# A change to a kernel

A Trainium2 kernel in raw Bass. Each change is traced through the code before it is run; then its result is given, and at the end why.

## The inputs

From the reference program:

~~~python
kernel_name = 'mk_adaln_d2_jaxref_r8_ca90e5'
~~~

The reference program's inputs, by name, type and shape:

~~~text
L0_attn_hidden_states: float32 [8, 256, 128]
L0_attn_Wq: float32 [128, 128]
L0_attn_bq: float32 [128]
L0_attn_Wv: float32 [128, 128]
L0_attn_bv: float32 [128]
L0_attn_anomaly_matrix: float32 [128, 128]
L0_ffn_router_w: float32 [128, 8]
L0_ffn_router_b: float32 [8]
L0_ffn_sw1: float32 [128, 256]
L0_ffn_sb1: float32 [256]
L0_ffn_sw2: float32 [256, 128]
L0_ffn_sb2: float32 [128]
L0_ffn_rw1: float32 [8, 128, 256]
L0_ffn_rb1: float32 [8, 256]
L0_ffn_rw2: float32 [8, 256, 128]
L0_ffn_rb2: float32 [8, 128]
L0_c: float32 [8, 128]
L0_wmod: float32 [128, 768]
L1_attn_Wq: float32 [128, 128]
L1_attn_bq: float32 [128]
L1_attn_Wk: float32 [128, 128]
L1_attn_bk: float32 [128]
L1_attn_Wv: float32 [128, 128]
L1_attn_bv: float32 [128]
L1_attn_temperature: float32 [16, 1, 1]
L1_ffn_gate_w: float32 [8, 128]
L1_ffn_w_gate: float32 [8, 128, 176]
L1_ffn_w_up: float32 [8, 128, 176]
L1_ffn_w_down: float32 [8, 176, 128]
L1_ffn_sw_gate: float32 [128, 176]
L1_ffn_sw_up: float32 [128, 176]
L1_ffn_sw_down: float32 [176, 128]
L1_ffn_shared_gate_w: float32 [1, 128]
L1_c: float32 [8, 128]
L1_wmod: float32 [128, 768]
~~~

## The kernel

This version passes the check below. Parts that the changes do not touch are left out, as marked.

~~~python
from contextlib import ExitStack
import concourse.bass as bass
from concourse import mybir
D = 128
B, S = 8, 256
TOK = B * S
NT = TOK // D
TPB = S // D
NP = B // 2
TPP = NT // NP
PT = TOK // NP
E = 8
# ... lines 13 to 18 left out
HEADS, DH = 16, 8
HPG = 4
NG = B * HEADS // HPG
GPB = HEADS // HPG
# ... lines 23 to 26 left out
STEPS0 = (E + 1) * C0
EPS = 1e-5
def two_block_adaln(nc, a, out, scratch):
    fp32, fp32r = mybir.dt.float32, mybir.dt.float32r
    bf16, u32 = mybir.dt.bfloat16, mybir.dt.uint32
    ACT, ALU, AX = mybir.ActivationFunctionType, mybir.AluOpType, mybir.AxisListType
    with ExitStack() as ctx:
        def sb(name, shape, dt=fp32):
            return ctx.enter_context(nc.sbuf_tensor(name, shape, dt))
        def sem(name):
            return ctx.enter_context(nc.semaphore(name))
        X = sb("X", [128, NT, D])
        SC = sb("SC", [128, NT, D])
        AO = SC
        XT = sb("XT", [128, TOK])
# ... lines 42 to 49 stand in the diff
            PR = sb_early("PR", [128, NT, S])
            PRT = sb_early("PRT", [128, B, TPB, S])
            tqT = sb_early("tqT", [128, TOK])
            V = sb_early("V", [128, NT, D])
            w0q = sb_early("w0q", [128, D]); w0v = sb_early("w0v", [128, D]); w0a = sb_early("w0a", [128, D])
            b0v = sb_early("b0v", [128, D])
            mrow0 = sb_early("mrow0", [128, B, D])
        EX = sb("EX", [128, 3, HPG, 2 * S])
        VS = sb("VS", [128, 2, GPP, S], fp32r)
        KS = sb("KS", [128, 2, GPP, S], fp32r)
        selstage = PRT[:, 2:B, :, :].rearrange("p b j q -> p (b j q)")[:, 0:E * D + FP]
        HH = tqT
        ident = sb("ident", [128, 128])
        identb = sb("identb", [128, 128], bf16)
# ... lines 64 to 77 stand in the diff
        b0q = sb("b0q", [128, 1])
        rw0 = sb("rw0", [128, E]); rb0 = sb("rb0", [128, E])
        ub0 = sb("ub0", [128, E + 1, C0]); sb2 = sb("sb2", [128, 1])
        db0 = tmp[0:3 * E, 2, 0:D]; dbr = tmp[0:3 * E, 2, D:2 * D]
        dbp = sb("dbp", [3 * E, 3, D], bf16)
# ... lines 83 to 86 left out
        WH = sb("WH", [128, 3 * FP], fp32r)
        WL = sb("WL", [128, 3 * FP], fp32r)
# ... lines 89 to 109 stand in the diff
        tif = sb("tif", [128, RP, 2]); tden = sb("tden", [128, RP]); trc = sb("trc", [128, RP])
        tw = sb("tw", [128, RP, 2]); oh = sb("oh", [128, RP, 2, E])
# ... lines 112 to 116 left out
        kvs = sb("kvs", [128, KVR, 4, D], fp32r)
        nm1 = sb("nm1", [128, 4, HPG, 2]); Z1 = sb("Z1", [128, 4, HPG, 2])
# ... lines 119 to 129 stand in the diff
                 "y_sb", "z_ps", "z_read", "g_ps", "u_ps", "gact_ready", "u_read",
                 "q1_ps", "q1_sb", "kv_ps",
                 "kvs_ready", "s1_ps", "nm1_ready", "e1_ready", "rz_ready", "qs_ready", "c1_ps",
                 "o1_ready", "gated", "x1_ready", "v_step", "pool_const"]
# ... lines 134 to 136 left out
        ld_x = [sem(f"ld_x{p}") for p in range(NP)]
        kv_out = [sem(f"kv_out{r}") for r in range(KVR)]
        kv_in = [sem(f"kv_in{p}") for p in range(NP)]
        ao_out = [sem(f"ao_out{b}") for b in range(B)]
        ao_in = [sem(f"ao_in{b}") for b in range(B)]
        stored = sem("stored")
        block = ctx.enter_context(nc.Block())
        def per_partition(v, n):
            return v.rearrange("(p n) -> p n", n=n)
        def tiles(p):
            return range(TPP * p, TPP * p + TPP)
        def half(p):
            return slice(TPP * (p % 2), TPP * (p % 2) + TPP)
        def summed(n):
# ... lines 151 to 171 stand in the diff
            load(rb0[:, :], a["L0_ffn_router_b"].partition_broadcast(128), "ld_b")
            load(ub0[:, :, :], a["ub0T"].rearrange("p (e c) -> p e c", c=C0), "ld_b")
            load(sb2[:, :], per_partition(a["L0_ffn_sb2"], 1), "ld_b")
            for n in range(3):
                load(db0[E * n:E * n + E, :], a["L0_ffn_rb2"], "ld_b")
            load(w0q[:, :], a["WqT0"], "ld_w0")
            load(w0v[:, :], a["WvT0"], "ld_w0")
            load(w0a[:, :], a["L0_attn_anomaly_matrix"], "ld_w0")
            load(b0q[:, :], per_partition(a["L0_attn_bq"], 1), "ld_w0")
            load(b0v[:, :], a["L0_attn_bv"].partition_broadcast(128), "ld_w0")
            load(rw0[:, :], a["L0_ffn_router_w"], "ld_w0")
            load(b1v[:, :], a["L1_attn_bv"].partition_broadcast(128), "ld_w0")
            ups = stage0[:, 0:STEPS0 * D].rearrange("p (e h) -> p e h", e=E + 1)
            downs = stage0[:, STEPS0 * D:].rearrange("p (e c d) -> p e c d", e=E + 1, c=C0)
            load(ups[:, 0:E, :], a["L0_ffn_rw1"].rearrange("e d h -> d e h"), "ld_f0")
# ... lines 187 to 218 left out
            def kv_load(p, stored_pairs):
                for r in range(KVR):
                    sp.wait_ge(kv_out[r], 16 * TPP * stored_pairs // KVR)
# ... lines 222 to 230 left out
            def attention_out(b):
                sp.wait_ge(s["o1_ready"], GPB * (b + 1))
                for j in range(HPG):
                    dst = scratch["ao"][b * S:(b + 1) * S, :].rearrange(
                        "(g j d h) c -> j d g (h c)", j=HPG, d=DH, h=2)[j]
                    sp.dma_start(dst, O[32 * j:32 * j + DH, b % 2, :, :]).then_inc(ao_out[b], 16)
# ... lines 237 to 256 left out
            attention_out(B - 2)
            attention_out(B - 1)
            for p in range(NP):
                sp.wait_ge(s["z_read"], NP + p + 1)
                sp.dma_start(out.rearrange("(t p) d -> p t d", p=128)[:, TPP * p:TPP * p + TPP, :],
                             X[:, TPP * p:TPP * p + TPP, :]).then_inc(stored, 16)
            sp.wait_ge(stored, 16 * NP)
        @block.gpsimd
        def _(pool):
            nc.gpsimd.memset(mhalf[:, :], -0.5).then_inc(s["pool_const"], 1)
            nc.gpsimd.memset(phalf[:, :], 0.5).then_inc(s["pool_const"], 1)
            nc.gpsimd.memset(ones[:, :], 1.0).then_inc(s["pool_const"], 1)
            pool.wait_ge(s["pool_const"], 3)
            def root(k, p):
                pool.wait_ge(s[f"ve_ready{k}"], p + 1)
# ... lines 272 to 291 stand in the diff
                nc.gpsimd.tensor_tensor(XL[:, p % 2, :], XT[:, cols(p)], XH[:, p % 2, :].bitcast(fp32), ALU.subtract
                                        ).then_inc(s["xl_ready"], 1)
            def low_part(u, source):
                pool.wait_ge(s["high_ready"], u + 1)
                if u >= 3:
                    pool.wait_ge(s["down_done"], u - 2)
# ... lines 298 to 304 stand in the diff
                if p + 1 < NP and i == 5:
                    low_input(0, p + 1)
                if p >= 1 and i == 8:
                    root(2, p - 1)
                if p + 2 < NP and i == 15:
                    root(1, p + 2)
            def clear(w):
                if w == 0:
                    pool.wait_ge(s["down_done"], summed(NP))
                    pool.wait_ge(s["low_ready"], NP * STEPS0)
# ... lines 315 to 340 left out
            def attention_residual(b):
# ... lines 342 to 347 left out
                nc.gpsimd.tensor_tensor(X[:, ts, :], X[:, ts, :], AO[:, ts, :], ALU.add).then_inc(s["x1_ready"], 1)
# ... lines 349 to 378 left out
        def _(dve):
            v = nc.vector
            step = [0]
            def link(ins):
                step[0] += 1
                ins.then_inc(s["v_step"], 1)
                dve.wait_ge(s["v_step"], step[0])
            def guard(dst, gate, tmp):
                v.tensor_scalar(tmp, gate, 0.0, 2.0, ALU.is_ge, ALU.mult)
                link(v.scalar_tensor_tensor(out=gate, in0=gate, scalar=-1.0, in1=gate, op0=ALU.mult, op1=ALU.max))
                link(v.tensor_scalar(gate, gate, 0.25, None, ALU.max))
                return v.scalar_tensor_tensor(out=dst, in0=tmp, scalar=-1.0, in1=gate,
                                              op0=ALU.add, op1=ALU.mult)
            def pair(p):
# ... lines 393 to 398 stand in the diff
                    last = v.bn_stats(st[:, t, :], X[:, t, :])
                link(last)
                for t in ts:
                    last = v.bn_aggr(mv[:, k, t, :], st[:, t, :])
                link(last)
                if half == 0:
                    return
                v.tensor_scalar(ve[:, k, pair(p)], mv[:, k, pair(p), 1], EPS, None, ALU.add
                                ).then_inc(s[f"ve_ready{k}"], 1)
            def ln_apply(k, p, half=None):
                dve.wait_ge(s[f"rstd_ready{k}"], p + 1)
                if k >= 1:
                    dve.wait_ge(s[f"xt_ps{k - 1}"], p + 1)
                for t in {None: tiles(p), 0: tiles(p)[0:2], 1: tiles(p)[2:4]}[half]:
                    last = v.tensor_scalar(SC[:, t, :], X[:, t, :], mv[:, k, t, 0:1],
                                           rstd[:, k, t:t + 1], ALU.subtract, ALU.mult)
                if half != 0:
                    last.then_inc(s[f"xn_ready{k}"], 1)
            def router_logits(l, p):
                n, n9, ts = NP * l + p, E + l, half(p)
                dve.wait_ge(s["r_ps"], n + 1)
                R = P[:, MISC, 0:TPP * n9].rearrange("p (t e) -> p t e", e=n9)
                if l == 0:
                    link(v.tensor_tensor(lg[:, ts, 0:E], R, rb0[:, :].unsqueeze(1).broadcast_to([128, TPP, E]), ALU.add))
                else:
                    link(v.tensor_copy(lg[:, ts, :], R))
                link(v.reduce_max(nmr[:, ts], lg[:, ts, 0:E], AX.X))
                if l == 1:
                    v.tensor_scalar(ld[:, ts, E], lg[:, ts, E], -1.0, None, ALU.mult)
                v.tensor_tensor(ld[:, ts, 0:E], lg[:, ts, 0:E],
                                nmr[:, ts].unsqueeze(2).broadcast_to([128, TPP, E]), ALU.subtract
                                ).then_inc(s["rd_ready"], 1)
            def router_weights(l, p, part):
# ... lines 432 to 462 left out
                if part == 3:
                    link(v.tensor_tensor(res[:, ts, 0:n9], W[:, ts, 0:n9], WP[:, ts, 0:n9], ALU.subtract))
                    link(v.tensor_copy(WP[:, ts, n9:2 * n9], res[:, ts, 0:n9]))
                    v.tensor_tensor(WP[:, ts, 2 * n9:3 * n9], res[:, ts, 0:n9], WP[:, ts, n9:2 * n9],
                                    ALU.subtract).then_inc(s["w_ready"], 1)
# ... lines 468 to 478 left out
            def add_experts(l, p):
                n = NP * l + p
                dve.wait_ge(s["z_ps"], n + 1)
                v.tensor_tensor(X[:, pair(p), :], X[:, pair(p), :],
                                P[:, MISC, :].rearrange("p (t d) -> p t d", d=D), ALU.add
                                ).then_inc(s["z_read"], 1)
                dve.wait_ge(s["z_read"], n + 1)
            def kv(*ts):
                for t in ts:
# ... lines 488 to 491 left out
                    ps = P[:, MISC, (t % 2) * 2 * D:(t % 2) * 2 * D + 2 * D]
                    v.tensor_tensor(kvf[:, t % 2, 0, :], ps[:, 0:D], b1v[:, :], ALU.add)
                    link(v.scalar_tensor_tensor(out=kvf[:, t % 2, 1, :], in0=ps[:, D:2 * D],
                                                scalar=temp[:, t % 2:t % 2 + 1], in1=b1kt[:, t % 2, :],
                                                op0=ALU.mult, op1=ALU.add))
                    link(v.tensor_copy(kvs[:, t % KVR, 0:4:2, :], kvf[:, t % 2, :, :]))
# ... lines 498 to 593 stand in the diff
                p, i = divmod(u, STEPS0)
                if i < E * C0:
# ... lines 596 to 599 left out
                    v.tensor_tensor(hidf[:, u % 2, :], act_out[:, u % 3, :], P[:, bank_bc(p * E + i // C0), :],
                                    ALU.mult).then_inc(s["bc_read"], 1)
                if p + 1 < NP:
                    if i == 7:
                        router_logits(0, p + 1)
# ... lines 605 to 610 left out
                if p >= 1:
# ... lines 612 to 619 left out
                    if i == 14 and p == 1:
                        dve.wait_ge(s["ld_w1"], 16 * N_LD["ld_w1"])
# ... lines 622 to 629 left out
            def maxima(g, h):
                bank = bank_s1(g, 2 * h)
                dve.wait_ge(s["s1_ps"], HPG * g + 2 * h + 2)
                v.tensor_reduce(nm1[:, g % 4, 2 * h:2 * h + 2, :],
                                P[:, bank:bank + 2, :].rearrange("p j (h s) -> p (j h) s", h=2),
                                AX.X, ALU.max, negate=True).then_inc(s["nm1_ready"], 1)
# ... lines 636 to 640 left out
            def outputs(g):
# ... lines 642 to 645 left out
                v.tensor_copy(O[:, b % 2, g % GPB, :], P[:, BANK_C1, 0:S]).then_inc(s["o1_ready"], 1)
# ... lines 647 to 681 left out
            for n in range(NP * C1):
# ... lines 683 to 691 left out
                v.tensor_tensor(hidf[:, n % 2, :], gu[:, n % 2, :], P[:, bank_bc(n), :],
                                ALU.mult).then_inc(s["bc_read"], 1)
                if p in (1, 2):
# ... lines 695 to 698 left out
                    if i in (1, 2):
                        ln_apply(3, p + 1, i - 1)
                if p in (0, 1) and i in (10, 11):
                    ln_stats(3, p + 2, i - 10)
# ... lines 703 to 708 left out
            add_experts(1, NP - 1)
        @block.scalar
# ... lines 711 to 719 stand in the diff
                    b = 2 * p + h
                    last = sc.activation(XT[:, b * S:(b + 1) * S], P[:, bank_xt0[p], h * S:(h + 1) * S],
                                         ACT.Identity, bias=mcol[:, 0, 0, b:b + 1], scale=mcol[:, 0, 1, b:b + 1])
                last.then_inc(s["hh_ready"], 1)
                act.wait_ge(s["hh_ready"], 2 * p + 1)
                sc.activation(HH[:, cols(p)], XT[:, cols(p)], ACT.Square).then_inc(s["hh_ready"], 1)
# ... lines 726 to 751 stand in the diff
                for h in range(2):
                    b = 2 * p + h
                    last = sc.activation(XT[:, b * S:(b + 1) * S], P[:, MISC, h * S:(h + 1) * S], ACT.Identity,
                                         bias=mcol[:, l, m, b:b + 1], scale=mcol[:, l, m + 1, b:b + 1])
                last.then_inc(s[f"xt_sb{k}"], 1)
            def high_input(l, p):
# ... lines 758 to 760 left out
                sc.activation(XH[:, p % 2, :], XT[:, cols(p)], ACT.Copy).then_inc(s["xh_ready"], 1)
            def router_exp(l, p):
                act.wait_ge(s["rd_ready"], NP * l + p + 1)
                sc.activation(ex[:, half(p), 0:E + l], ld[:, half(p), 0:E + l], ACT.Exp).then_inc(s["rex_ready"], 1)
# ... lines 765 to 769 left out
            def queries_out(p):
                act.wait_ge(s["q1_ps"], p + 1)
                sc.activation(qT[:, cols(p)], P[:, MISC, :], ACT.Identity, bias=b1q[:, :]).then_inc(s["q1_sb"], 1)
            def high_part(u, source):
                if u >= 3:
                    act.wait_ge(s["down_done"], u - 2)
                sc.activation(hidh[:, u % 3, :], source, ACT.Copy).then_inc(s["high_ready"], 1)
# ... lines 777 to 780 left out
            act.wait_ge(s["ld_b"], 16 * N_LD["ld_b"])
            act.wait_ge(s["ld_w1"], 16 * N_LD["ld_w1"])
# ... lines 783 to 790 left out
            for u in range(NP * STEPS0):
# ... lines 792 to 799 left out
                sc.activation(act_out[:, u % 3, :], P[:, bank_up(u), :], ACT.Gelu,
                              bias=ub0[:, i // C0, i % C0:i % C0 + 1]).then_inc(s["act_ready"], 1)
# ... lines 802 to 846 left out
            for n in range(NP * C1):
# ... lines 848 to 853 left out
                sc.activation(act_out[:, n % 3, :], P[:, bank_g(n), :], ACT.Silu).then_inc(s["gact_ready"], 1)
# ... lines 855 to 867 left out
        def _(pe):
            mm = nc.tensor.matmul
            reader = {}
            def claim(bank, who, value):
                if bank in reader:
                    pe.wait_ge(*reader[bank])
                reader[bank] = (s[who], value)
            def split_mm(bank, w, m, xh, xl, start, stop):
# ... lines 876 to 953 stand in the diff
                n, n9, k = NP * l + p, E + l, (1, 3)[l]
                pe.wait_ge(s[f"xt_sb{k}"], p + 1)
                claim(MISC, "rd_ready", n + 1)
                for i, t in enumerate(tiles(p)):
                    last = mm(P[:, MISC, i * n9:(i + 1) * n9], XT[:, t * D:(t + 1) * D],
                              (rw0, rw1)[l][:, :], start=True, stop=True)
                last.then_inc(s["r_ps"], 1)
            def weights_back(l, p):
                n, n9 = NP * l + p, E + l
                pe.wait_ge(s["w_ready"], n + 1)
                claim(MISC, "wt_sb", n + 1)
                for i, t in enumerate(tiles(p)):
                    last = nc.tensor.transpose(P[0:3 * n9, MISC, 0:PT // 2].bitcast(bf16)[:, i * D:(i + 1) * D],
                                               WP[:, TPP * (p % 2) + i, 0:3 * n9], identb[:, :])
                last.then_inc(s["wt_ps"], 1)
            def tokens_back(l, p):
                n = NP * l + p
                pe.wait_ge(s["y_sb"], n + 1)
                claim(MISC, "z_read", n + 1)
                for i in range(TPP):
                    last = nc.tensor.transpose(P[:, MISC, i * D:(i + 1) * D], yT[:, n % 2, i * D:(i + 1) * D],
                                               ident[:, :])
                last.then_inc(s["z_ps"], 1)
            def project_q(p):
                pe.wait_ge(s["xt_sb2"], p + 1)
                claim(MISC, "q1_sb", p + 1)
                mm(P[:, MISC, :], w1q[:, :], XT[:, cols(p)], start=True, stop=True).then_inc(s["q1_ps"], 1)
            def project_kv(n):
                claim(MISC, "kvs_ready", 2 * n + 2)
                for i in range(2):
                    t = 2 * n + i
# ... lines 985 to 996 stand in the diff
                if i == 0:
                    claim(bank_y0[p], "y_sb", p + 1)
                    for n in range(3):
                        mm(P[:, bank_y0[p], :], dbp[:, n, :], WPT[0:3 * E, p % 2, :], start=(n == 0), stop=False)
                pe.wait_ge(s["high_ready"], u + 1)
                pe.wait_ge(s["low_ready"], u + 1)
                last = split_mm(bank_y0[p], (STEPS0 + i) * D, D, hidh[:, u % 3, :], hidl[:, u % 3, :],
                                False, i == STEPS0 - 1)
                last.then_inc(s["down_done"], 1)
            for u in range(NP * STEPS0):
                p, i = divmod(u, STEPS0)
# ... lines 1008 to 1064 left out
            for g in range(NG):
# ... lines 1066 to 1078 left out
                if g == 9:
                    pe.wait_ge(s["ld_r1"], 16 * N_LD["ld_r1"])
# ... lines 1081 to 1104 left out
            for n in range(NP * C1):
# ... lines 1106 to 1119 left out
                if p in (1, 2):
                    if i == 4:
                        transpose_tokens(3, p + 1, MISC)
                    if i == 7:
                        route(1, p + 1)
# ... lines 1125 to 1129 left out
                down1(n)
            tokens_back(1, NP - 1)
# ... lines 1132 to 1143 stand in the diff
bank_y1 = 5
def bank_up(u):
# ... lines 1146 to 1151 stand in the diff
    return n % 2
def bank_u(n):
    return (2, 6)[n % 2]
_NAMED = ["L0_wmod", "L1_wmod", "L0_attn_anomaly_matrix", "L0_attn_bq", "L0_attn_bv",
# ... lines 1156 to 1159 left out
def kernel(**inputs):
# ... lines 1161 to 1178 left out
    put("sel0", np.tile(np.repeat(np.eye(E, dtype=np.float32), D, axis=1), (3, 1)))
    sel1 = np.tile(np.repeat(np.eye(E + 1, dtype=np.float32), H1, axis=1), (3, 1))
# ... lines 1181 to 1190 left out
~~~

## The check

Each version is built for the chip and then run in the instruction-level simulator with its race detector on. The run must end, and the outputs must be finite and agree with the reference within bounds. A version can fail by a data race, a semaphore race, a deadlock, NaN or inf, wrong values, a read of memory that it has not written, or a refusal by the build. The simulator fills memory that was never written with NaN and refuses most reads of bytes that still belong to an earlier tile. The race detector takes semaphore waits and drains, with what follows from them, as order. Queue order serves between TensorE's matmuls and transposes, except in the row-tile case below; on another engine it does not order a compute instruction's write after an earlier compute instruction's read, whatever the distance. It also counts as data races, when nothing orders them, two engines on one PSUM bank and 32-partition quadrant, reads included; two matmuls from different row tiles of one tiling mode into one bank and quadrant; and two Pool instructions in which different Q7 cores both read or both write the same 16 partitions, the cores being counted from each operand's start partition. A wait on an engine's compute instruction covers its earlier compute instructions. Most reads of SBUF or PSUM bytes last written under another tensor's name are refused, padding included.

## Change 1, to the kernel above

~~~diff
--- before.py
+++ after.py
@@ -42,8 +42,6 @@
         XH = sb("XH", [128, 2, PT], fp32r)
         XL = sb("XL", [128, 2, PT], fp32r)
         qT = sb("qT", [128, TOK])
-        with ExitStack() as first:
-            stage0 = first.enter_context(nc.sbuf_tensor("stage0", [128, 2 * STEPS0 * D], fp32))
         with ExitStack() as early:
             def sb_early(name, shape, dt=fp32):
                 return early.enter_context(nc.sbuf_tensor(name, shape, dt))
@@ -64,14 +62,16 @@
         ones = sb("ones", [128, 128])
         iota = sb("iota", [128, E])
         yT = sb("yT", [128, 2, PT])
-        O = sb("O", [128, 2, GPB, S])
         tmp = sb("tmp", [128, 4, PT])
         gu = tmp[:, 0:2, :]
         hidf = tmp[:, 2:4, :]
+        with ExitStack() as first:
+            stage0 = first.enter_context(nc.sbuf_tensor("stage0", [128, 2 * STEPS0 * D], fp32))
         with ExitStack() as between:
             EX3 = between.enter_context(nc.sbuf_tensor("EX3", [128, HPG, 2 * S], fp32))
         hidh = sb("hidh", [128, 3, PT], fp32r)
         hidl = sb("hidl", [128, 3, PT], fp32r)
+        O = sb("O", [128, 2, GPB, S])
         def ex1(g, j):
             return EX[:, g % 4, j, :] if g % 4 < 3 else EX3[:, j, :]
         stage1 = tmp[:, :, :].rearrange("p r n -> p (r n)")[:, 0:FP]
@@ -89,21 +89,19 @@
         wmod = sb("wmod", [128, 2, 6 * D])
         act_out = wmod[:, :, :].rearrange("p l n -> p (l n)").rearrange("p (r n) -> p r n", r=3)
         cT = sb("cT", [128, 2, B]); scT = sb("scT", [128, 2, B])
-        scB = O[:, :, :, :].rearrange("p r g n -> p (r g n)").rearrange("p (l b d) -> p l b d", l=2, b=B)
         sel0f = selstage[0:3 * E, 0:E * D]; sel0 = sb("sel0", [3 * E, E * D], bf16)
         sel1f = selstage[0:3 * (E + 1), E * D:]; sel1 = sb("sel1", [3 * (E + 1), FP], bf16)
         mrow1 = sb("mrow1", [128, B, D])
         mcol = sb("mcol", [128, 2, 6, B])
-        gtmp = tqT[:, :].rearrange("p (l b d) -> p l b d", l=2, b=B)
         gtmc = sb("gtmc", [128, 2, B])
         st = sb("st", [128, NT, 6]); mv = sb("mv", [128, 4, NT, 2])
         ve = sb("ve", [128, 4, NT]); rstd = sb("rstd", [128, 4, NT])
         mhalf = sb("mhalf", [128, NT]); phalf = sb("phalf", [128, NT])
-        dg = tmp[:, 0, :].rearrange("p (t d) -> p t d", d=D); ss = sb("ss", [128, NT]); nrm = sb("nrm", [128, NT])
+        dg = tmp[:, 0:4:3, :].rearrange("p r (t d) -> p r t d", d=D); ss = sb("ss", [128, NT]); nrm = sb("nrm", [128, NT])
         rn = sb("rn", [128, NT])
         nm0 = sb("nm0", [128, NT]); nms0 = sb("nms0", [128, NT]); Z0 = sb("Z0", [128, NT])
         nz = sb("nz", [128, NT])
-        ctmp = tmp[:, 1, 0:TPB * D].rearrange("p (t d) -> p t d", d=D)
+        ctmp = tmp[:, 1, :].rearrange("p (r t d) -> p r t d", r=2, d=D)
         RP = 2 * TPP
         lg = sb("lg", [128, RP, E + 1]); ld = sb("ld", [128, RP, E + 1]); ex = sb("ex", [128, RP, E + 1])
         nmr = sb("nmr", [128, RP]); top = sb("top", [128, RP, 8]); tix = sb("tix", [128, RP, 8], u32)
@@ -119,11 +117,11 @@
         rz1 = sb("rz1", [128, 4, HPG, 2])
         qs4 = sb("qs4", [128, 2, HPG, 2, HPG, DH])
         P = ctx.enter_context(nc.psum_tensor("P", [128, 8, PT], fp32))
-        names = ["ld_c", "ld_b", "ld_w0", "ld_f0", "ld_w1", "ld_r1", "silu_done", "identb_done",
-                 "scb_done", "const_done", "mod_ps", "mod_sb", "mod_done", "ss_ps", "ss_ready",
+        names = ["ld_c", "ld_b", "ld_w0", "ld_f0", "ld_w1", "ld_r1", "ld_m1", "silu_done", "identb_done",
+                 "const_done", "sel_done", "mod_ps", "mod_sb", "mod_done", "gates_ready", "gate_ps", "gate_sb", "ss_ps", "ss_ready",
                  "hh_ready", "nrm_ready", "dg_ready", "rn_ps",
                  "q0_ps", "q0_sb", "v0_ps", "v0_sb", "tq_ps", "tq_sb",
-                 "s0_ps", "nm0_ready", "p0_ready", "pt_ps", "pt_sb", "c0_ps", "c0_read",
+                 "s0_ps", "nm0_ready", "p0_ready", "pt_ps", "pt_sb", "c0_ps", "c0_read", "x0_ready",
                  "w0_high", "w0_low", "zeroed", "stage_loaded", "w1_high", "w1_low",
                  "xh_ready", "xl_ready", "r_ps", "rd_ready", "rex_ready", "w_ready", "wt_ps", "wt_sb",
                  "up_ps", "act_ready", "bc_ps", "bc_read", "high_ready", "low_ready", "down_done",
@@ -151,21 +149,22 @@
             return min(n, NP) * STEPS0 + max(n - NP, 0) * C1
         def cols(p):
             return slice(PT * p, PT * p + PT)
-        N_LD = {"ld_c": 5, "ld_b": 9, "ld_w0": 7, "ld_f0": 4, "ld_w1": 6, "ld_r1": 2}
+        N_LD = {"ld_c": 3, "ld_m1": 2, "ld_b": 9, "ld_w0": 7, "ld_f0": 4, "ld_w1": 6, "ld_r1": 2}
         @block.sync
         def _(sp):
             def load(dst, src, name):
                 sp.dma_start(dst, src).then_inc(s[name], 16)
-            load(cT[:, 0, :], a["c0T"], "ld_c")
-            load(wmod[:, 0, :], a["L0_wmod"], "ld_c")
             for p in range(NP):
                 sp.dma_start(X[:, TPP * p:TPP * p + TPP, :],
                              a["x"].rearrange("(t p) d -> p t d", p=128)[:, TPP * p:TPP * p + TPP, :]
                              ).then_inc(ld_x[p], 16)
                 if p == 0:
-                    load(cT[:, 1, :], a["c1T"], "ld_c")
+                    load(cT[:, 0, :], a["c0T"], "ld_c")
+                    load(wmod[:, 0, :], a["L0_wmod"], "ld_c")
                     load(ident[:, :], a["ident"], "ld_c")
-                    load(wmod[:, 1, :], a["L1_wmod"], "ld_c")
+                if p == 1:
+                    load(cT[:, 1, :], a["c1T"], "ld_m1")
+                    load(wmod[:, 1, :], a["L1_wmod"], "ld_m1")
             load(iota[:, :], a["iota"].partition_broadcast(128), "ld_b")
             load(sel0f[:, :], a["sel0"], "ld_b")
             load(sel1f[:, :], a["sel1"], "ld_b")
@@ -272,20 +271,36 @@
                 ts = slice(TPP * p, TPP * p + TPP)
                 nc.gpsimd.tensor_tensor(rstd[:, k, ts], ve[:, k, ts], mhalf[:, 0:TPP], ALU.pow
                                         ).then_inc(s[f"rstd_ready{k}"], 1)
-            for p in range(NP):
-                root(0, p)
-            for p in range(NP):
+            def norm(p):
                 pool.wait_ge(s["ss_ready"], p + 1)
                 ts = slice(TPP * p, TPP * p + TPP)
                 nc.gpsimd.tensor_tensor(nrm[:, ts], ss[:, ts], phalf[:, 0:TPP], ALU.pow
                                         ).then_inc(s["nrm_ready"], 1)
-            pool.wait_ge(s["ld_f0"], 16 * N_LD["ld_f0"])
-            for n in range(2 * STEPS0 // 4):
+            def add_attention0(b):
+                pool.wait_ge(s["c0_read"], b + 1)
+                ts = slice(TPB * b, TPB * b + TPB)
+                nc.gpsimd.tensor_tensor(X[:, ts, :], X[:, ts, :], ctmp[:, b % 2, :, :], ALU.add
+                                        ).then_inc(s["x0_ready"], 1)
+            def low_weights(n):
                 pool.wait_ge(s["w0_high"], n + 1)
                 c = slice(4 * D * n, 4 * D * n + 4 * D)
                 nc.gpsimd.tensor_tensor(WL[:, c], stage0[:, c], WH[:, c].bitcast(fp32), ALU.subtract
                                         ).then_inc(s["w0_low"], 1)
-            root(1, 0)
+            root(0, 0)
+            root(0, 1)
+            root(0, 2)
+            norm(0)
+            root(0, 3)
+            for p in range(1, NP):
+                norm(p)
+            for b in range(B):
+                low_weights(b)
+                add_attention0(b)
+                if b == 2:
+                    root(1, 0)
+                if b == 5:
+                    root(1, 1)
+            low_weights(B)
             def low_input(l, p):
                 n = NP * l + p
                 pool.wait_ge(s["xh_ready"], n + 1)
@@ -298,7 +313,6 @@
                 nc.gpsimd.tensor_tensor(hidl[:, u % 3, :], source, hidh[:, u % 3, :].bitcast(fp32), ALU.subtract
                                         ).then_inc(s["low_ready"], 1)
             low_input(0, 0)
-            root(1, 1)
             for u in range(NP * STEPS0):
                 p, i = divmod(u, STEPS0)
                 low_part(u, act_out[:, u % 3, :] if i >= E * C0 else hidf[:, u % 2, :])
@@ -393,6 +407,8 @@
                 return slice(TPP * p, TPP * p + TPP)
             def ln_stats(k, p, half=None):
                 ts = {None: tiles(p), 0: tiles(p)[0:2], 1: tiles(p)[2:4]}[half]
+                if k == 1:
+                    dve.wait_ge(s["x0_ready"], 2 * p + (1 if half == 0 else 2))
                 if k == 3:
                     dve.wait_ge(s["x1_ready"], 2 * p + (1 if half == 0 else 2))
                 for t in ts:
@@ -498,96 +514,108 @@
                     v.tensor_tensor(kvs[:, t % KVR, 1:4:2, :], kvf[:, t % 2, :, :],
                                     kvs[:, t % KVR, 0:4:2, :].bitcast(fp32), ALU.subtract
                                     ).then_inc(s["kvs_ready"], 1)
-            for p in range(NP):
-                dve.wait_ge(ld_x[p], 16)
-                if p == 1:
-                    dve.wait_ge(s["silu_done"], 1)
-                    for l in range(2):
-                        last = v.tensor_copy(scB[:, l, :, :], scT[:, l, :].unsqueeze(2).broadcast_to([128, B, D]))
-                    last.then_inc(s["scb_done"], 1)
-                ln_stats(0, p)
-            for p in range(NP):
-                ln_apply(0, p)
-            dve.wait_ge(s["mod_ps"], 1)
-            link(v.tensor_copy(mcol[:, :, :, :], P[:, 0, 0:12 * B].rearrange("p (l m b) -> p l m b", l=2, m=6)))
-            v.tensor_copy(mcol[:, :, 0, 0:1], mcol[:, :, 0, 0:1]).then_inc(s["mod_sb"], 1)
-            for m in (1, 4):
-                last = v.tensor_scalar(mcol[:, :, m, :], mcol[:, :, m, :], 1.0, None, ALU.add)
-            last.then_inc(s["mod_done"], 1)
-            for h in range(4):
-                dve.wait_ge(s["mod_ps"], h + 2)
-                v.tensor_copy((mrow0, mrow1)[h // 2][:, 4 * (h % 2):4 * (h % 2) + 4, :],
-                              P[:, h, :].rearrange("p (b d) -> p b d", d=D)).then_inc(s["mod_sb"], 1)
-            dve.wait_ge(s["ld_b"], 16 * N_LD["ld_b"])
-            v.tensor_copy(sel0[:, :], sel0f)
-            v.tensor_copy(sel1[:, :], sel1f)
-            link(v.tensor_copy(dbp[:, 0, :], db0[:, :]))
-            link(v.tensor_tensor(dbr[:, :], db0[:, :], dbp[:, 0, :], ALU.subtract))
-            link(v.tensor_copy(dbp[:, 1, :], dbr[:, :]))
-            v.tensor_tensor(dbp[:, 2, :], dbr[:, :], dbp[:, 1, :], ALU.subtract).then_inc(s["const_done"], 1)
+            def modulation(l):
+                dve.wait_ge(s["mod_ps"], l + 1)
+                v.tensor_copy(mcol[:, l, :, :], P[:, bank_mod[l], 0:6 * B].rearrange("p (m b) -> p m b", m=6)
+                              ).then_inc(s["mod_sb"], 1)
+                dve.wait_ge(s["mod_sb"], l + 1)
+                for m in (1, 4):
+                    last = v.tensor_scalar(mcol[:, l, m, :], mcol[:, l, m, :], 1.0, None, ALU.add)
+                last.then_inc(s["mod_done"], 1)
+                guard(mcol[:, l, 2:6:3, :], mcol[:, l, 2:6:3, :], gtmc[:, :, :]).then_inc(s["gates_ready"], 1)
+                dve.wait_ge(s["gates_ready"], l + 1)
+            def squares_sum(p):
+                dve.wait_ge(s["ss_ps"], p + 1)
+                v.tensor_copy(ss[:, pair(p)], P[:, bank_ss[p], 0:TPP]).then_inc(s["ss_ready"], 1)
             def norms(p):
                 dve.wait_ge(s["nrm_ready"], p + 1)
                 link(v.tensor_scalar(rn[:, pair(p)], nrm[:, pair(p)], 1e-9, None, ALU.add))
                 link(v.reciprocal(rn[:, pair(p)], rn[:, pair(p)]))
-                if p >= 1:
-                    dve.wait_ge(s["rn_ps"], p)
-                for i, t in enumerate(tiles(p)):
-                    last = v.tensor_scalar(dg[:, i, :], ident[:, :], rn[:, t:t + 1], None, ALU.mult)
-                last.then_inc(s["dg_ready"], 1)
-            for p in range(NP):
-                dve.wait_ge(s["ss_ps"], p + 1)
-                v.tensor_copy(ss[:, pair(p)], P[:, bank_ss[p], 0:TPP]).then_inc(s["ss_ready"], 1)
-                if p >= 1:
-                    norms(p - 1)
-            norms(NP - 1)
-            for p in range(NP):
+                if p >= 2:
+                    dve.wait_ge(s["rn_ps"], p - 1)
+                v.tensor_tensor(dg[:, p % 2, :, :], ident[:, :].unsqueeze(1).broadcast_to([128, TPP, D]),
+                                rn[:, pair(p)].unsqueeze(2).broadcast_to([128, TPP, D]), ALU.mult
+                                ).then_inc(s["dg_ready"], 1)
+            def unit_input(p):
                 dve.wait_ge(s["rn_ps"], p + 1)
                 v.tensor_tensor(XT[:, cols(p)], XT[:, cols(p)], P[:, bank_rn[p], :], ALU.mult
                                 ).then_inc(s["xt_sb0"], 1)
-            dve.wait_ge(s["mod_sb"], 5)
-            for l, rows in enumerate((mrow0, mrow1)):
-                rows = rows[:, :, :].rearrange("p b d -> p (b d)")
-                link(guard(rows, rows, gtmp[:, l, :, :].rearrange("p b d -> p (b d)")))
-            link(guard(mcol[:, :, 5, :], mcol[:, :, 5, :], gtmc[:, :, :]))
-            dve.wait_ge(s["ld_w0"], 16 * N_LD["ld_w0"])
-            for p in range(NP):
+            def values(p):
                 dve.wait_ge(s["v0_ps"], p + 1)
                 v.tensor_tensor(V[:, pair(p), :],
                                 P[:, bank_v0[p], :].rearrange("p (t d) -> p t d", d=D),
                                 b0v[:, :].unsqueeze(1).broadcast_to([128, TPP, D]), ALU.add).then_inc(s["v0_sb"], 1)
-            for p in range(NP):
-                dve.wait_ge(s["tq_ps"], p + 1)
-                v.tensor_copy(tqT[:, cols(p)], P[:, bank_tq[p], :]).then_inc(s["tq_sb"], 1)
-            for b in range(B):
+            def maxima0(b):
                 dve.wait_ge(s["s0_ps"], b + 1)
                 ts = slice(TPB * b, TPB * b + TPB)
-                link(v.reduce_max(nm0[:, ts], P[:, bank_s0[b], :].rearrange("p (i t) -> p i t", i=TPB), AX.X))
+                link(v.reduce_max(nm0[:, ts], P[:, bank_s0(b), :].rearrange("p (i t) -> p i t", i=TPB), AX.X))
                 v.tensor_scalar(nms0[:, ts], nm0[:, ts], -(D ** -0.5), None, ALU.mult).then_inc(s["nm0_ready"], 1)
             def context0(b):
                 dve.wait_ge(s["c0_ps"], b + 1)
                 ts = slice(TPB * b, TPB * b + TPB)
                 link(v.reciprocal(nz[:, ts], Z0[:, ts]))
                 link(v.tensor_tensor(nz[:, ts], nz[:, ts], nrm[:, ts], ALU.mult))
+                dve.wait_ge(s["gate_sb"], 2)
+                if b >= 2:
+                    dve.wait_ge(s["x0_ready"], b - 1)
                 for i in range(TPB):
                     t = TPB * b + i
-                    last = v.scalar_tensor_tensor(out=ctmp[:, i, :], in0=P[:, bank_c0[b], i * D:(i + 1) * D],
+                    last = v.scalar_tensor_tensor(out=ctmp[:, b % 2, i, :], in0=P[:, bank_c0(b), i * D:(i + 1) * D],
                                                   scalar=nz[:, t:t + 1], in1=mrow0[:, b, :],
                                                   op0=ALU.mult, op1=ALU.mult)
-                link(last)
-                v.tensor_tensor(X[:, ts, :], X[:, ts, :], ctmp[:, :, :], ALU.add).then_inc(s["c0_read"], 1)
-                dve.wait_ge(s["c0_read"], b + 1)
-            context0(0)
-            context0(1)
-            ln_stats(1, 0)
-            context0(2)
-            ln_apply(1, 0)
-            context0(3)
-            context0(4)
-            ln_stats(1, 1)
-            context0(5)
-            router_logits(0, 0)
-            context0(6)
-            context0(7)
+                last.then_inc(s["c0_read"], 1)
+            def statistics0(p):
+                dve.wait_ge(ld_x[p], 16)
+                ln_stats(0, p)
+            statistics0(0)
+            ln_apply(0, 0)
+            statistics0(1)
+            modulation(0)
+            ln_apply(0, 1)
+            statistics0(2)
+            squares_sum(0)
+            ln_apply(0, 2)
+            norms(0)
+            modulation(1)
+            statistics0(3)
+            squares_sum(1)
+            ln_apply(0, 3)
+            unit_input(0)
+            norms(1)
+            squares_sum(2)
+            dve.wait_ge(s["ld_w0"], 16 * N_LD["ld_w0"])
+            values(0)
+            unit_input(1)
+            squares_sum(3)
+            norms(2)
+            for b in range(B + 3):
+                if b < B:
+                    maxima0(b)
+                if b == 0:
+                    values(1)
+                if b == 1:
+                    unit_input(2)
+                    norms(3)
+                if b == 2:
+                    unit_input(3)
+                if b in (3, 4):
+                    values(b - 1)
+                if b >= 3:
+                    context0(b - 3)
+                if b == 5:
+                    ln_stats(1, 0)
+                if b == 6:
+                    ln_apply(1, 0)
+                if b == 7:
+                    dve.wait_ge(s["ld_b"], 16 * N_LD["ld_b"])
+                    link(v.tensor_copy(dbp[:, 0, :], db0[:, :]))
+                    link(v.tensor_tensor(dbr[:, :], db0[:, :], dbp[:, 0, :], ALU.subtract))
+                    link(v.tensor_copy(dbp[:, 1, :], dbr[:, :]))
+                    v.tensor_tensor(dbp[:, 2, :], dbr[:, :], dbp[:, 1, :], ALU.subtract).then_inc(s["const_done"], 1)
+                if b == 8:
+                    ln_stats(1, 1)
+                if b == 9:
+                    router_logits(0, 0)
             for part in range(4):
                 router_weights(0, 0, part)
             for u in range(NP * STEPS0):
@@ -711,9 +739,11 @@
         def _(act):
             sc = nc.scalar
             act.wait_ge(s["ld_c"], 16 * N_LD["ld_c"])
-            sc.activation(scT[:, :, :], cT[:, :, :], ACT.Silu).then_inc(s["silu_done"], 1)
+            sc.activation(scT[:, 0, :], cT[:, 0, :], ACT.Silu).then_inc(s["silu_done"], 1)
+            act.wait_ge(s["ld_m1"], 16 * N_LD["ld_m1"])
+            sc.activation(scT[:, 1, :], cT[:, 1, :], ACT.Silu).then_inc(s["silu_done"], 1)
             sc.activation(identb[:, :], ident[:, :], ACT.Copy).then_inc(s["identb_done"], 1)
-            for p in range(NP):
+            def modulate0(p):
                 act.wait_ge(s["xt_ps0"], p + 1)
                 act.wait_ge(s["mod_done"], 1)
                 for h in range(2):
@@ -726,26 +756,57 @@
             def high_weights(n):
                 c = slice(4 * D * n, 4 * D * n + 4 * D)
                 sc.activation(WH[:, c], stage0[:, c], ACT.Copy).then_inc(s["w0_high"], 1)
-            act.wait_ge(s["ld_f0"], 16 * N_LD["ld_f0"])
-            for n in range(2 * STEPS0 // 4):
-                high_weights(n)
-            act.wait_ge(s["ld_w0"], 16 * N_LD["ld_w0"])
-            for p in range(NP):
+            def queries0(p):
                 act.wait_ge(s["q0_ps"], p + 1)
                 sc.activation(qT[:, cols(p)], P[:, bank_q0[p], :], ACT.Identity, bias=b0q[:, :]).then_inc(s["q0_sb"], 1)
-            act.wait_ge(s["const_done"], 1)
-            act.wait_ge(s["w0_low"], 2 * STEPS0 // 4)
-            for b in range(B):
-                act.wait_ge(s["nm0_ready"], b + 1)
-                for i in range(TPB):
-                    t = TPB * b + i
-                    sc.activation(PR[:, t, :], P[:, bank_s0[b], i * S:(i + 1) * S], ACT.Exp,
-                                  bias=nms0[:, t:t + 1], scale=D ** -0.5,
-                                  accum_out=Z0[:, t:t + 1]).then_inc(s["p0_ready"], 1)
-            for b in range(B):
-                act.wait_ge(s["pt_ps"], b + 1)
-                sc.activation(PRT[:, b, :, :], P[:, bank_pt[b], :].rearrange("p (j q) -> p j q", j=TPB),
-                              ACT.Copy).then_inc(s["pt_sb"], 1)
+            def anomaly_queries(p):
+                act.wait_ge(s["tq_ps"], p + 1)
+                sc.activation(tqT[:, cols(p)], P[:, bank_tq[p], :], ACT.Copy).then_inc(s["tq_sb"], 1)
+            def gate_rows(h):
+                act.wait_ge(s["gate_ps"], h + 1)
+                sc.activation((mrow0, mrow1)[h // 2][:, 4 * (h % 2):4 * (h % 2) + 4, :],
+                              P[:, bank_gate[h], :].rearrange("p (b d) -> p b d", d=D), ACT.Copy
+                              ).then_inc(s["gate_sb"], 1)
+            for p in range(NP):
+                modulate0(p)
+            act.wait_ge(s["ld_w0"], 16 * N_LD["ld_w0"])
+            queries0(0)
+            anomaly_queries(0)
+            queries0(1)
+            for b in range(B + 3):
+                if b == 1:
+                    anomaly_queries(1)
+                if b < B:
+                    act.wait_ge(s["nm0_ready"], b + 1)
+                    for i in range(TPB):
+                        t = TPB * b + i
+                        sc.activation(PR[:, t, :], P[:, bank_s0(b), i * S:(i + 1) * S], ACT.Exp,
+                                      bias=nms0[:, t:t + 1], scale=D ** -0.5,
+                                      accum_out=Z0[:, t:t + 1]).then_inc(s["p0_ready"], 1)
+                if b in (1, 3):
+                    queries0(2 + b // 2)
+                if b in (2, 4):
+                    anomaly_queries(1 + b // 2)
+                if b == 0:
+                    act.wait_ge(s["ld_b"], 16 * N_LD["ld_b"])
+                    sc.activation(sel0[:, :], sel0f, ACT.Copy).then_inc(s["sel_done"], 1)
+                if b == 3:
+                    sc.activation(sel1[:, :], sel1f, ACT.Copy).then_inc(s["sel_done"], 1)
+                if b in (2, 6):
+                    gate_rows(b // 2 - 1)
+                    gate_rows(b // 2)
+                if b == 4:
+                    act.wait_ge(s["sel_done"], 2)
+                if b == 0:
+                    act.wait_ge(s["ld_f0"], 16 * N_LD["ld_f0"])
+                if b < B:
+                    high_weights(b)
+                if b == B:
+                    high_weights(B)
+                if 2 <= b < B + 2:
+                    act.wait_ge(s["pt_ps"], b - 1)
+                    sc.activation(PRT[:, b - 2, :, :], P[:, bank_pt(b - 2), :].rearrange("p (j q) -> p j q", j=TPB),
+                                  ACT.Copy).then_inc(s["pt_sb"], 1)
             def modulate(k, p):
                 l, m = ((0, 3), (1, 0), (1, 3))[k - 1]
                 act.wait_ge(s[f"xt_ps{k}"], p + 1)
@@ -876,78 +937,79 @@
                 mm(P[:, bank, :], WH[:, w:w + m], xh, start=start, stop=False)
                 mm(P[:, bank, :], WL[:, w:w + m], xh, start=False, stop=False)
                 return mm(P[:, bank, :], WH[:, w:w + m], xl, start=False, stop=stop)
-            pe.wait_ge(s["silu_done"], 1)
-            claim(0, "mod_sb", 1)
-            for l in range(2):
+            def modulation(l):
+                pe.wait_ge(s["silu_done"], l + 1)
+                claim(bank_mod[l], "mod_sb", l + 1)
                 for m in range(6):
-                    last = mm(P[:, 0, (l * 6 + m) * B:(l * 6 + m + 1) * B], wmod[:, l, m * D:(m + 1) * D],
+                    last = mm(P[:, bank_mod[l], m * B:(m + 1) * B], wmod[:, l, m * D:(m + 1) * D],
                               scT[:, l, :], start=True, stop=True)
-            last.then_inc(s["mod_ps"], 1)
+                last.then_inc(s["mod_ps"], 1)
             def transpose_tokens(k, p, bank):
                 pe.wait_ge(s[f"xn_ready{k}"], p + 1)
                 claim(bank, f"xt_sb{k}", p + 1)
                 for i, t in enumerate(tiles(p)):
                     last = nc.tensor.transpose(P[:, bank, i * D:(i + 1) * D], SC[:, t, :], ident[:, :])
                 last.then_inc(s[f"xt_ps{k}"], 1)
-            for p in range(NP):
+            def transpose0(p):
                 transpose_tokens(0, p, bank_xt0[p])
                 reader[bank_xt0[p]] = (s["hh_ready"], 2 * p + 1)
-            pe.wait_ge(s["scb_done"], 1)
-            for h in range(4):
-                claim(h, "mod_sb", h + 2)
+            def gate_rows(h):
+                pe.wait_ge(s["gates_ready"], h // 2 + 1)
+                claim(bank_gate[h], "gate_sb", h + 1)
                 for i in range(4):
-                    last = mm(P[:, h, i * D:(i + 1) * D], scB[:, h // 2, 4 * (h % 2) + i, :],
-                              wmod[:, h // 2, 2 * D:3 * D], start=True, stop=True)
-                last.then_inc(s["mod_ps"], 1)
-            pe.wait_ge(s["pool_const"], 3)
-            for p in range(NP):
+                    last = mm(P[:, bank_gate[h], i * D:(i + 1) * D],
+                              mcol[:, h // 2, 2, 4 * (h % 2) + i:4 * (h % 2) + i + 1].broadcast_to([128, 128]),
+                              ident[:, :], start=True, stop=True)
+                last.then_inc(s["gate_ps"], 1)
+            def squares_sum(p):
+                pe.wait_ge(s["pool_const"], 3)
                 pe.wait_ge(s["hh_ready"], 2 * p + 2)
                 claim(bank_ss[p], "ss_ready", p + 1)
                 for i, t in enumerate(tiles(p)):
                     last = mm(P[:, bank_ss[p], i:i + 1], HH[:, t * D:(t + 1) * D], ones[:, 0:1], start=True, stop=True)
                 last.then_inc(s["ss_ps"], 1)
-            for p in range(NP):
+            def norms(p):
                 pe.wait_ge(s["dg_ready"], p + 1)
                 claim(bank_rn[p], "xt_sb0", p + 1)
-                mm(P[:, bank_rn[p], :], ones[:, :], dg[:, :, :].rearrange("p t d -> p (t d)"), start=True, stop=True
-                   ).then_inc(s["rn_ps"], 1)
-            pe.wait_ge(s["ld_w0"], 16 * N_LD["ld_w0"])
-            for p in range(NP):
+                mm(P[:, bank_rn[p], :], ones[:, :], dg[:, p % 2, :, :].rearrange("p t d -> p (t d)"),
+                   start=True, stop=True).then_inc(s["rn_ps"], 1)
+            def project_q0(p):
                 pe.wait_ge(s["xt_sb0"], p + 1)
                 claim(bank_q0[p], "q0_sb", p + 1)
                 mm(P[:, bank_q0[p], :], w0q[:, :], XT[:, cols(p)], start=True, stop=True).then_inc(s["q0_ps"], 1)
+            def project_v0(p):
                 claim(bank_v0[p], "v0_sb", p + 1)
                 for i, t in enumerate(tiles(p)):
                     last = mm(P[:, bank_v0[p], i * D:(i + 1) * D], XT[:, t * D:(t + 1) * D], w0v[:, :],
                               start=True, stop=True)
                 last.then_inc(s["v0_ps"], 1)
-            for p in range(NP):
+            def anomaly_queries(p):
                 pe.wait_ge(s["q0_sb"], p + 1)
                 claim(bank_tq[p], "tq_sb", p + 1)
                 mm(P[:, bank_tq[p], :], w0a[:, :], qT[:, cols(p)], start=True, stop=True).then_inc(s["tq_ps"], 1)
-            for b in range(B):
+            def scores0(b):
                 pe.wait_ge(s["tq_sb"], b // 2 + 1)
-                claim(bank_s0[b], "p0_ready", TPB * (b + 1))
+                claim(bank_s0(b), "p0_ready", TPB * (b + 1))
                 for i in range(TPB):
                     t = TPB * b + i
-                    last = mm(P[:, bank_s0[b], i * S:(i + 1) * S], qT[:, t * D:(t + 1) * D],
+                    last = mm(P[:, bank_s0(b), i * S:(i + 1) * S], qT[:, t * D:(t + 1) * D],
                               tqT[:, b * S:(b + 1) * S], start=True, stop=True)
                 last.then_inc(s["s0_ps"], 1)
-            for b in range(B):
+            def transpose_numerators(b):
                 pe.wait_ge(s["p0_ready"], TPB * (b + 1))
-                claim(bank_pt[b], "pt_sb", b + 1)
+                claim(bank_pt(b), "pt_sb", b + 1)
                 for j in range(TPB):
                     for i in range(TPB):
-                        last = nc.tensor.transpose(P[:, bank_pt[b], j * S + i * D:j * S + (i + 1) * D],
+                        last = nc.tensor.transpose(P[:, bank_pt(b), j * S + i * D:j * S + (i + 1) * D],
                                                    PR[:, TPB * b + i, j * D:(j + 1) * D], ident[:, :])
                 last.then_inc(s["pt_ps"], 1)
-            for b in range(B):
+            def context0(b):
                 pe.wait_ge(s["pt_sb"], b + 1)
                 pe.wait_ge(s["v0_sb"], b // 2 + 1)
-                claim(bank_c0[b], "c0_read", b + 1)
+                claim(bank_c0(b), "c0_read", b + 1)
                 for i in range(TPB):
                     for j in range(TPB):
-                        last = mm(P[:, bank_c0[b], i * D:(i + 1) * D], PRT[:, b, j, i * D:(i + 1) * D],
+                        last = mm(P[:, bank_c0(b), i * D:(i + 1) * D], PRT[:, b, j, i * D:(i + 1) * D],
                                   V[:, TPB * b + j, :], start=(j == 0), stop=(j == TPB - 1))
                 last.then_inc(s["c0_ps"], 1)
             def route(l, p):
@@ -985,12 +1047,57 @@
                     last = mm(P[:, MISC, i * 2 * D:(i + 1) * 2 * D], XT[:, t * D:(t + 1) * D],
                               w1vk[:, :], start=True, stop=True)
                 last.then_inc(s["kv_ps"], 1)
-            transpose_tokens(1, 0, MISC)
-            route(0, 0)
+            modulation(0)
+            transpose0(0)
+            transpose0(1)
+            squares_sum(0)
+            modulation(1)
+            transpose0(2)
+            norms(0)
+            squares_sum(1)
+            transpose0(3)
+            pe.wait_ge(s["ld_w0"], 16 * N_LD["ld_w0"])
+            project_q0(0)
+            squares_sum(2)
+            project_v0(0)
+            norms(1)
+            anomaly_queries(0)
+            squares_sum(3)
+            project_q0(1)
+            project_v0(1)
+            for b in range(B + 3):
+                if b < B:
+                    scores0(b)
+                if b == 0:
+                    anomaly_queries(1)
+                    norms(2)
+                if b == 1:
+                    project_q0(2)
+                    norms(3)
+                if b in (2, 6):
+                    gate_rows(b // 2 - 1)
+                    gate_rows(b // 2)
+                if b == 2:
+                    project_v0(2)
+                if b == 3:
+                    project_q0(3)
+                if 2 <= b < B + 2:
+                    transpose_numerators(b - 2)
+                if b in (2, 4):
+                    anomaly_queries(1 + b // 2)
+                if b == 3:
+                    project_v0(3)
+                if b >= 3:
+                    context0(b - 3)
+                if b == 7:
+                    transpose_tokens(1, 0, MISC)
+                if b == 9:
+                    route(0, 0)
             pe.wait_ge(s["identb_done"], 1)
             weights_back(0, 0)
             pe.wait_ge(s["w0_low"], 2 * STEPS0 // 4)
             pe.wait_ge(s["const_done"], 1)
+            pe.wait_ge(s["sel_done"], 2)
             pe.wait_ge(s["ld_w1"], 16 * N_LD["ld_w1"])
             def down0(u):
                 p, i = divmod(u, STEPS0)
@@ -1132,12 +1239,11 @@
 bank_xt0 = [4, 5, 6, 7]
 bank_ss = [0, 1, 2, 3]
 bank_rn = [4, 5, 6, 7]
-bank_q0 = [0, 1, 2, 3]
-bank_v0 = [4, 5, 6, 7]
-bank_tq = [0, 1, 2, 3]
-bank_s0 = [4, 5, 6, 7, 0, 1, 2, 3]
-bank_pt = [4, 5, 6, 7, 0, 1, 2, 3]
-bank_c0 = [7, 0, 1, 2, 3, 4, 5, 6]
+bank_q0 = [0, 1, 6, 7]
+bank_v0 = [2, 3, 7, 6]
+bank_tq = [4, 5, 6, 7]
+bank_mod = [0, 1]
+bank_gate = [6, 7, 6, 7]
 MISC = 7
 BANK_C1 = 6
 bank_y0 = [5, 6, 5, 6]
@@ -1146,6 +1252,12 @@
     return u % 3
 def bank_bc(m):
     return 3 + m % 2
+def bank_s0(b):
+    return b % 2
+def bank_pt(b):
+    return 2 + b % 2
+def bank_c0(b):
+    return 4 + b % 2
 def bank_s1(g, j):
     return 2 * ((2 * g + j // 2) % 3) + j % 2
 def bank_g(n):
~~~

### Trace

1. The diff, hunk by hunk.
- stage0 moves from before the early group to just before EX3, hidh, hidl; O moves after hidl.
- scB and gtmp go; dg takes rows 0 and 3 of tmp; ctmp takes row 1 in two halves.
- New semaphores: ld_m1, sel_done, gates_ready, gate_ps, gate_sb, x0_ready. scb_done goes.
- SP: ld_c has 3 loads, ld_m1 has 2.
- Pool: norm, add_attention0 and low_weights are interleaved.
- DVE: ln_stats(1) waits x0_ready; setup is software-pipelined.
- ACT: Silu is split; gate rows, tqT copies and sel copies move here; the loop runs over B + 3.
- PE: per-step functions, gate rows from broadcast mcol, and a loop over B + 3.
- Bank tables: bank_v0 = [2, 3, 7, 6], bank_gate = [6, 7, 6, 7], bank_tq = [4, 5, 6, 7], bank_s0/pt/c0 in 0-1, 2-3, 4-5.

2. stage0 alias. The index i reaches 15 and the low-weights slices 0 to 8 of 512 fill 2*STEPS0*D, so STEPS0 = 18 and stage0 is 18432 B. hidh and hidl are 6144 B each, so stage0 also covers 6144 B of O. Can hidh be written while stage0 is still read? PE waits `s["w0_low"], 2 * STEPS0 // 4` = 9 before the expert loop, and Pool's ninth subtraction waited for w0_high 9. The hidh source depends on that PE work. O no longer holds scB. No overlap in time shows.

3. tmp. dg rows 0 and 3, ctmp row 1, and db0/dbr in row 2 are disjoint. ctmp reuse at b >= 2 waits `x0_ready, b - 1`; dg reuse at p >= 2 waits rn_ps p - 1. Both match the two-slot depth.

4. selstage lies in PRT[:, 2:8]. ACT first writes PRT[:, 2] at b = 4, after `act.wait_ge(s["sel_done"], 2)`, with the sel1 copy at b = 3. That closes.

5. HH = tqT. ACT writes tqT cols(p) after tq_ps p + 1, and PE issues squares_sum(p) before anomaly_queries(p) for all four p. The wait covers those earlier PE reads.

6. Counts: ld_c = c0T, L0_wmod, ident = 3; ld_m1 = 2. modulation(l) raises mod_ps, mod_sb, mod_done and gates_ready once per l. These agree.

7. Startup order by hand.
- PE modulation(0) takes bank 0, then transpose0(0), transpose0(1) need xn_ready0 of 1 and 2. DVE supplies both, with modulation(0) between them waiting mod_ps 1, already issued.
- PE squares_sum(0) claims bank 0 on mod_sb 1, and needs hh_ready 2 from ACT modulate0(0).
- DVE ln_apply(0, 2) needs rstd_ready0 of 3. Pool has root(0, 2) before norm(0).
- DVE modulation(1) needs mod_ps 2, issued before transpose0(2).
- DVE values(0) needs v0_ps 1. project_v0(0) claims bank 2, reader ss_ready 3, which DVE raised before values(0).
- PE anomaly_queries(0) needs q0_sb 1 from ACT queries0(0), and bank 4 needs xt_sb0 1. All of it advances.

8. Loop trips 0 and 1.
- PE b = 0: scores0(0) in bank 0, anomaly_queries(1) in bank 5, norms(2) in bank 6.
- ACT b = 0: the two exponentials, sel0, high_weights(0).
- PE b = 1: scores0(1), project_q0(2) in bank 6 after xt_sb0 3, and norms(3) in bank 7, leaving reader[7] = (xt_sb0, 4).
- ACT b = 1: anomaly_queries(1), exponentials, queries0(2), giving q0_sb 3. No stall here.

9. Trip b = 2 on PE, in code order.
- scores0(2) waits tq_sb 2, met.
- gate_rows(0): bank 6, reader q0_sb 3, met; gate_ps becomes 1.
- gate_rows(1): bank 7, waits xt_sb0 4. DVE at b = 2 runs maxima0(2) and then unit_input(3), so it is met. gate_ps becomes 2 and `claim(bank_gate[h], "gate_sb", h + 1)` leaves reader[7] = (gate_sb, 2).
- project_v0(2): `claim(bank_v0[p], "v0_sb", p + 1)` with bank_v0[2] = 7, so PE waits for gate_sb >= 2.
- Only later come transpose_numerators(0) and, under `if b in (2, 4)`, anomaly_queries(2), which raises tq_ps from 2 to 3.

10. Does ACT reach gate_rows without tq_ps 3? ACT at b = 2, in code order: the exponentials of batch 2 after nm0_ready 3; then `if b in (2, 4): anomaly_queries(1 + b // 2)`, that is anomaly_queries(2), with `act.wait_ge(s["tq_ps"], p + 1)` = 3; then `if b in (2, 6): gate_rows(b // 2 - 1)` and gate_rows(1). ACT therefore stops at tq_ps >= 3 with gate_sb at 0.

11. Can anything else release either side? tq_ps is raised only by PE anomaly_queries, which has run for p = 0 and 1, so it is 2. gate_sb is raised only by ACT gate_rows. PE waits for gate_sb 2 and ACT waits for tq_ps 3, each behind the other's wait. Each wait stands in its engine's own instruction stream, so neither can be passed. The cycle holds on every schedule.

12. Consequence for the others. DVE reaches b = 3 and waits s0_ps 4, which PE never issues. Pool stops after low_weights(1), in add_attention0(1) at the latest, since c0_read stays at 0; in fact add_attention0(0) already waits c0_read 1.

13. Remaining places. The gate stationary `mcol[...].broadcast_to([128, 128])` with ident gives, in every output row, mcol over d, the wanted row; both operands are fp32 in SBUF. The new dg product broadcasts two SBUF inputs from partition 0. stage0's move adds no permanent bytes, and the buffers after it exceed 18432 B, so no new peak arises. Nothing printed calls for a refusal.

14. Weighing: steps 2 to 6 and 13 leave no earlier certain fault, and the circular wait between PE's bank 7 claim and ACT's tq_ps wait at b = 2 does not depend on timing. The expected result is a run that stops there.

Verdict before the run: it deadlocks (chance of passing: 3 in 100).

### Result

The version deadlocked.

~~~text
DeadlockException: Deadlock detected!
simulate(): machine quiescent with 50 timeline(s) still parked — deadlock:
  core 0 I-1174: parked on SemWait { wait: SyncWait { sync_type: semaphore, id: 129, ant_name: Some("s0_ps"), wait_mode: sem_ge_imm, wait_value: Some(4), wait_reg: None }, receive_overhead_ns: 7 }
  core 0 I-2982: parked on SemWait { wait: SyncWait { sync_type: semaphore, id: 127, ant_name: Some("tq_ps"), wait_mode: sem_ge_imm, wait_value: Some(3), wait_reg: None }, receive_overhead_ns: 8 }
[cut]
~~~

## Trying a fix

Steps 9 to 11 found it: I-2982, parked on tq_ps >= 3, is ACT's anomaly_queries(2); s0_ps >= 4 is DVE's maxima0(3). The message is cut there. ACT must read gate banks 6 and 7 before waiting for tq_ps 3, matching PE's order.

~~~diff
--- before.py
+++ after.py
@@ -786,6 +786,4 @@
                 if b in (1, 3):
                     queries0(2 + b // 2)
-                if b in (2, 4):
-                    anomaly_queries(1 + b // 2)
                 if b == 0:
                     act.wait_ge(s["ld_b"], 16 * N_LD["ld_b"])
@@ -796,4 +794,6 @@
                     gate_rows(b // 2 - 1)
                     gate_rows(b // 2)
+                if b in (2, 4):
+                    anomaly_queries(1 + b // 2)
                 if b == 4:
                     act.wait_ge(s["sel_done"], 2)
~~~

ACT's gate reads need only gate_ps 2, which PE raises after q0_sb 3 and xt_sb0 4, both available. PE then passes project_v0(2) and raises tq_ps to 3. Later trips also advance by hand: bank 7 passes through v0_sb 3, q0_sb 4, tq_sb 4 and gate_sb 4. No count or buffer changes. A race or wrong alias in later code, hidden by the stop or by left-out lines, is the remaining risk. Chance of passing: 83 in 100.

The patched version passed the check.

The passing run confirms the cure for the simulator, and no second fault had been hidden by the stop; the patched version was not run on a chip. The patch only reorders ACT's calls, so bank claims, counts and the change's pipelining stay. In trip 2 the `tqT` copy of pair 2 now comes behind gate rows 0 and 1. In trip 4 no other ACT call stands between the old place and the new one, so the copy of pair 3 keeps its order. The named left-out lines caused no failure.

## Why change 1 failed

The deciding rule comes from the code: each engine's waits stand in its own stream, and a bank's last reader must finish before PE refills it. Before the change the phases ran one after another, and DVE drained the gate banks, so no gate read stood behind ACT's queries. The Trainium skill's architecture page states that every engine has its own instruction stream and synchronizes through semaphores, so a chip would hang as well (not run).

The trace in hindsight. The verdict of a deadlock was right. Steps 9 to 11 decided it and hold. Step 12 is false in one clause: "Pool stops after low_weights(1)". Pool runs `low_weights(0)` and then stops in `add_attention0(0)` on `c0_read` 1, so `low_weights(1)` is not reached; the step's own end says so. The pass of the patched version also answers, for the simulator, the doubts on stage0, tmp, selstage and tqT in steps 2 to 5. The finding did not rest on left-out lines.

To carry over. When phases are software-pipelined over shared PSUM banks, list for each trip the order in which the producer engine claims banks and the order in which the reading engine drains them, and check that no drain stands behind a wait for work the producer issues only after the claim.
